# A change to a kernel

A Trainium2 kernel in Tile for eight cores. Each change is traced through the code before it is run; then its result is given, and at the end why.

## The inputs

From the reference program:

~~~python
kernel_name = 'mk_flamingo_gated_d1_seqx_r4_7792cc'
~~~

The reference program's inputs, by name, type and shape, before any split over the cores:

~~~text
x: bfloat16 [16, 128, 1024]
ctx_4096: bfloat16 [16, 128, 1024]
g_xattn: bfloat16 [1]
g_ffn: bfloat16 [1]
L0_xattn_Wq: bfloat16 [1024, 1024]
L0_xattn_Wk: bfloat16 [1024, 256]
L0_xattn_Wv: bfloat16 [1024, 256]
L0_xattn_Wo: bfloat16 [1024, 1024]
L0_ffn_W_gate: bfloat16 [2752, 1024]
L0_ffn_W_up: bfloat16 [2752, 1024]
L0_ffn_W_down: bfloat16 [1024, 2752]
~~~

## The kernel

This version passes the check below.

~~~python
from contextlib import ExitStack
from concourse import bass, mybir
from concourse.libnrt import (
    PhysicalAddress,
    get_dma_mask_from_physical,
    logical_to_physical_core_id,
)
BF = mybir.dt.bfloat16
F32 = mybir.dt.float32
AF = mybir.ActivationFunctionType
ALU = mybir.AluOpType
AX = mybir.AxisListType
ET = mybir.EngineType
GROUPS = [list(range(8))]
ALL8 = ("core_a", "core_b", "hbm")
FS = 344
ROWS = [128, 128, 88]
ORDER = [(b, hq, p) for hq in range(2) for b in range(2) for p in range(2)]
N_ARMS = 512
ORDER_OF_WORK = """
pm0 pm1 A0 A2 R0 Q3a Q1a R2 Q3b Q1b Qc3a C0 A1 Qc1a B0 Q0a R1 m0 Q2a f06 X0 A3 f02 e0 B1 Q2b R3
Q0b m1 Qc2a C1 f04 Qc0a X1 f00 A6 f03 e1 B3 V0a R6 V0b m3 A5 f05 Vc0 C3 R5 X3 D1 e3 D0 r1 r0 B5
E1 A4 m5 C5 E0 X5 R4 B6 V1a m6 e5 V1b f13 B4 T00 m4 f07 Vc1 C4 A7 f01 t00a X4 f15 B2 D5 e4 R7
W000 m2 D4 r5 C2 E5 X2 r4 f14 B7 D3 e2 E4 W001 f11 T01 f16 m7 C6 C7 t01a f10 X6 X7 r3 D2 E3 e7
W002 r2 E2 W003 f12 e6 T10 x00 D7 W010 f17 D6 W011 t10v r6 r7 W012 E6 E7 W013 y00 T11 W110 x01
t11a W100 y01 W101 g0 W102 s0 W103 a0 W111 x10 W112 Y01 y10 Y00 z01a W113 z00v S5 S4 x11 G1 y11
G0 g1 s1 S4ca G2 a1 S5ca Y11 Y10 z11a G3 z10v
"""
EPS = 1e-5
LAST = [(0, 0, [512]), (0, 512, [512]), (1, 0, [256]), (1, 256, [256]), (1, 512, [256]), (1, 768, [128, 128])]
def input_shard_spec():
    return {
        "x": (ALL8, None, None),
        "ctx_4096": (ALL8, None, None),
        "L0_ffn_W_gate": (ALL8, None),
        "L0_ffn_W_up": (ALL8, None),
        "L0_ffn_W_down": (ALL8, None),
    }
def kernel(tc, ins, outs):
    nc = tc.nc
    x, ctx = ins["x"], ins["ctx_4096"]
    wq, wk, wv, wo = (ins["L0_xattn_W" + c] for c in "qkvo")
    wg, wu, wd = (ins["L0_ffn_W_" + c] for c in ("gate", "up", "down"))
    out = outs[0]
    with (
        tc.sbuf_pool(name="big", bufs=1) as big,
        tc.sbuf_pool(name="small", bufs=1) as small,
        tc.sbuf_pool(name="rot", bufs=2) as rot,
        ExitStack() as stack,
    ):
        body(tc, nc, stack, big, small, rot, x, ctx, wq, wk, wv, wo, wg, wu, wd,
             ins["g_xattn"], ins["g_ffn"], out)
def body(tc, nc, stack, big, small, rot, x, ctx, wq, wk, wv, wo, wg, wu, wd, g1, g2, out):
    pe, dve, act, pool, sp = nc.tensor, nc.vector, nc.scalar, nc.gpsimd, nc.sync
    def at(shape, off, name, dt=BF):
        return big.tile(shape, dt, name=name, offset=off)
    OW = [0, 32768, 65536]
    ctx_s = at([128, 2, 1024], 69632, "ctx_s")
    ctxT = at([128, 8, 256], 73728, "ctxT")
    xn = at([128, 2, 1024], 77824, "xn")
    xnT = at([128, 8, 256], 81920, "xnT")
    wk_s = at([128, 8, 256], 88064, "wk_s")
    wv_s = at([128, 8, 256], 92160, "wv_s")
    wq_r = at([128, 8, 1024], 49152, "wq_r")
    wq_s = at([128, 8, 2, 4, 4, 32], 96256, "wq_s")
    wo_s = at([128, 8, 1024], 112640, "wo_s")
    ngu = [at([128, 2, -(-n // 32), 256], 135168 + 4096 * i, f"ngu{i}") for i, n in enumerate(ROWS)]
    ndr = at([128, 8, 88], 150528, "ndr")
    sgu = [at([128, 16 * n], 151936 + 4096 * i, f"sgu{i}") for i, n in enumerate(ROWS)]
    sd = at([128, 22, 128], 163456, "sd")
    x_s = at([128, 2, 1024], 169088, "x_s")
    qT = at([128, 2, 2, 4, 128], 173184, "qT")
    kT = at([128, 2, 256], 177280, "kT")
    V = at([128, 2, 8, 34], 178304, "V")
    x1 = at([128, 2, 1024], 187648, "x1", F32)
    act.preload_act_table_set("natural_log_exp_and_others")
    gb = small.tile([128, 2], BF, name="gb")
    act.dma_start(out=gb[:, 0:1], in_=g1[None, :].to_broadcast([128, 1]))
    act.dma_start(out=gb[:, 1:2], in_=g2[None, :].to_broadcast([128, 1]))
    for b in range(2):
        sp.dma_start(out=x_s[:, b, :], in_=x[b])
    for b in range(2):
        sp.dma_start(out=ctx_s[:, b, :], in_=ctx[b])
    sp.dma_start(out=wk_s[:], in_=wk[:, :].rearrange("(k p) n -> p k n", p=128))
    wqv = wq[:, :].rearrange("(k p) n -> p k n", p=128)
    for i, ks in ((0, slice(0, 4)), (0, slice(4, 8)), (1, slice(0, 8))):
        sp.dma_start(out=wq_r[:, ks, i * 512:(i + 1) * 512], in_=wqv[:, ks, i * 512:(i + 1) * 512])
    sp.dma_start(out=wv_s[:], in_=wv[:, :].rearrange("(k p) n -> p k n", p=128))
    def blocks(i):
        if i < 2:
            return [(64 * c + 32 * i, 32 * c) for c in range(4)]
        return [(256, 0), (288, 32), (312, 56)]
    def load_share(i):
        for j, src in enumerate((wg, wu)):
            for c, (row, _) in enumerate(blocks(i)):
                sp.dma_start(out=ngu[i][:, j, c, :],
                             in_=src[row:row + 32, :].rearrange("f (q e) -> q f e", q=4))
    load_share(0)
    wdv = wd[:, :].rearrange("d (r f) -> d r f", f=FS)
    sp.dma_start(out=ndr[:], in_=wdv[:, :, 256:344])
    wov = wo[:, :].rearrange("(k p) n -> p k n", p=128)
    for ks in (slice(0, 4), slice(4, 8)):
        sp.dma_start(out=wo_s[:, ks, :], in_=wov[:, ks, :])
    load_share(1)
    load_share(2)
    ident = small.tile([128, 128], BF, name="ident")
    pool.memset(ident[:], 0.0)
    pool.affine_select(out=ident[:], in_=ident[:], compare_op=ALU.not_equal, fill=1.0,
                       base=0, pattern=[[-1, 128]], channel_multiplier=1)
    eps = small.tile([128, 1], F32, name="eps")
    dve.memset(eps[:], EPS)
    dve.memset(V[:, :, :, 32:33], 1.0)
    mbuf = [small.tile([128, 4, 32], BF, name=f"mbuf{u}") for u in range(8)]
    for u in range(8):
        (pool if u > 1 else dve).memset(mbuf[u][:], 0.0)
    N = {}
    def stats(src, b, i, tag):
        if ("st", tag, b) not in N:
            N["st", tag, b] = rot.tile([128, 2, 6], F32, name="st" + tag)
        dve.bn_stats(out=N["st", tag, b][:, i, :], in_=src[:, b, i * 512:(i + 1) * 512])
    def aggr(b, tag):
        mv = N["mv", tag, b] = rot.tile([128, 2], F32, name="mv" + tag)
        dve.bn_aggr(out=mv[:], in_=N["st", tag, b][:].rearrange("p a c -> p (a c)"))
    def rstd(b, tag):
        mv = N["mv", tag, b]
        rs = N["rs", tag, b] = rot.tile([128, 1], F32, name="rs" + tag)
        act.activation(out=rs[:], in_=mv[:, 1:2], func=AF.Ln, bias=eps[:])
        act.activation(out=rs[:], in_=rs[:], func=AF.Exp, scale=-0.5)
    def apply(src, dst, b, tag):
        dve.tensor_scalar(out=dst[:, b, :], in0=src[:, b, :], scalar1=N["mv", tag, b][:, 0:1],
                          scalar2=N["rs", tag, b][:], op0=ALU.subtract, op1=ALU.mult)
    def half_transposed(src, dst, b, c, copy):
        t = pt([128, 4, 128], BF)
        for k in range(4 * c, 4 * c + 4):
            cols = (src[:, b, :].rearrange("p (d k) -> p k d", k=8)[:, k, :] if src is x2n
                    else src[:, b, k * 128:(k + 1) * 128])
            pe.transpose(t[:, k % 4, :], cols, ident[:])
        copy(out=dst[:, 4 * c:4 * c + 4, b * 128:(b + 1) * 128], in_=t[:])
    def transposed(src, dst, b, copies=(dve.tensor_copy, act.copy)):
        for c, copy in enumerate(copies):
            half_transposed(src, dst, b, c, copy)
    attn = at([128, 2, 1024], 199936, "attn")
    attnT = at([128, 8, 256], 69632, "attnT")
    x2n = at([128, 2, 1024], 88064, "x2n")
    x2nT = at([128, 8, 256], 195840, "x2nT")
    tg = small.tile([128, 2], F32, name="tg")
    WGU = [at([128, 8, 2, 8, n], OW[i], f"WGU{i}") for i, n in enumerate(ROWS)]
    WD = [at([128, 8, 11, 128], (88064, 112640)[i], f"WD{i}") for i in range(2)]
    pp = stack.enter_context(tc.psum_pool(name="pp", bufs=3))
    pw = stack.enter_context(tc.psum_pool(name="pw", bufs=1))
    early = tc.psum_pool(name="early", bufs=4)
    pools = [early.__enter__()]
    def pt(shape, dt=F32):
        return pools[-1].tile(shape, dt, name="p")
    idle = small.tile([128, 512], BF, name="idle")
    dve.memset(idle[:], 0.0)
    def warm(n, t=None):
        t = t or pt([128, 512])
        for _ in range(n):
            pe.matmul(t[:], lhsT=idle[:, 0:128], rhs=idle[:], start=True, stop=True)
    with tc.manual_schedule(engines={ET.PE, ET.DVE, ET.Activation}):
        warm(8)
        sel = small.tile([128, 4, 128], BF, name="sel")
        sel1 = small.tile([128, 4], F32, name="sel1")
        dve.tensor_reduce(out=sel1[:], in_=ident[:].rearrange("p (h r) -> p r h", h=4)[:, 0:4, :],
                          axis=AX.X, op=ALU.add)
        dve.tensor_copy(out=sel[:], in_=sel1[:].unsqueeze(2).to_broadcast([128, 4, 128]))
        def k_proj(hq):
            t = pt([128, 256])
            for k in range(8):
                pe.matmul(t[:], lhsT=wk_s[:, k, hq * 128:(hq + 1) * 128], rhs=ctxT[:, k, :],
                          start=k == 0, stop=k == 7)
            act.copy(out=kT[:, hq, :], in_=t[:])
        def v_proj(b, hq):
            t = pt([128, 128])
            for k in range(8):
                pe.matmul(t[:], lhsT=ctxT[:, k, b * 128:(b + 1) * 128], rhs=wv_s[:, k, hq * 128:(hq + 1) * 128],
                          start=k == 0, stop=k == 7)
            act.copy(out=V[:, b, 4 * hq:4 * hq + 4, 0:32], in_=t[:].rearrange("p (h d) -> p h d", d=32))
        for b in range(2):
            stats(x_s, b, 0, "a")
            stats(x_s, b, 1, "a")
            if b:
                transposed(ctx_s, ctxT, 0)
            aggr(b, "a")
            rstd(b, "a")
        apply(x_s, xn, 0, "a")
        transposed(ctx_s, ctxT, 1)
        apply(x_s, xn, 1, "a")
        transposed(xn, xnT, 0)
        k_proj(0)
        transposed(xn, xnT, 1)
        k_proj(1)
        gf = small.tile([128, 2], F32, name="gf")
        dve.tensor_scalar(out=gf[:], in0=gb[:], scalar1=20.0, scalar2=-20.0, op0=ALU.min, op1=ALU.max)
        act.activation(out=gf[:], in_=gf[:], func=AF.Exp, scale=2.0)
        dve.tensor_scalar(out=gf[:], in0=gf[:], scalar1=1.0, scalar2=None, op0=ALU.add)
        dve.reciprocal(out=gf[:], in_=gf[:])
        dve.tensor_scalar(out=tg[:], in0=gf[:], scalar1=-2.0, scalar2=1.0, op0=ALU.mult, op1=ALU.add)
        def q_permute(hq, ks, gs=range(4)):
            src = wq_r[:, ks, hq * 512:(hq + 1) * 512].rearrange(
                "p k (h g d) -> p k h g d", h=4, g=4)
            for g in gs:
                (dve if g < 2 else pool).tensor_copy(
                    out=wq_s[:, ks, hq, g, :, :], in_=src[:, :, :, g, :])
        def q_proj(hq, g):
            t = pt([128, 256])
            for k in range(8):
                pe.matmul(t[:], lhsT=wq_s[:, k, hq, g, :, :].rearrange("p h d -> p (h d)"),
                          rhs=xnT[:, k, :], start=k == 0, stop=k == 7)
                if k == 3:
                    yield
            (act.copy if g % 2 or hq else dve.tensor_copy)(
                out=qT[:, hq, :, g, :], in_=t[:].rearrange("p (b q) -> p b q", b=2))
            yield
        def flip_gu(i, j, only=None):
            n = ROWS[i]
            rows = sgu[i][:, 0:16 * n].rearrange("p (j k f) -> p j k f", j=2, k=8)
            src = ngu[i][:, j].rearrange("p c (d k) -> p c k d", k=8)
            for c, (_, f) in enumerate(blocks(i)):
                if only in (None, c):
                    dve.transpose(out=rows[:, j, :, f:f + 32], in_=src[:, c, :, :])
        def load_d():
            view = wd[:, :].rearrange("(a c) (r f) -> a c r f", c=4, f=FS)
            for q in range(4):
                sp.dma_start(out=ndm[32 * q:32 * q + 32], in_=view[:, :, :, 64 * q:64 * q + 64])
        def flip_d(i, c):
            dve.transpose(out=sd[:, 8 * i:8 * i + 8, :].rearrange("p r (a c) -> p c r a", c=4)[:, c],
                          in_=ndm[:, c, :, 32 * i:32 * i + 32])
        def spread(qs):
            t = pt([128, 128 * len(qs)], BF)
            for n, q in enumerate(qs):
                c = (q - 16) * 128 if q < 21 else 576
                pe.transpose(t[:, n * 128:(n + 1) * 128],
                             ndr[:].rearrange("p r f -> p (r f)")[:, c:c + 128], ident[:])
            copy = (yield) or act.copy
            copy(out=sd[:, qs[0]:qs[-1] + 1, :], in_=t[:].rearrange("p (n c) -> p n c", c=128))
            yield
        def send_gu(*pieces):
            send([(WGU[i][:].rearrange("p r j k f -> p r (j k f)"), sgu[i][:, 0:16 * ROWS[i]])
                  for i in pieces])
        def send(pairs):
            views = [(d, s_) for d, s_ in pairs]
            with tc.collective(replica_groups=GROUPS, shared_outs=[d for d, _ in views],
                               sems=len(views)) as cc:
                incs = [cc.remote_dma_broadcast_einops(d, s_, remote_sem=cc.sems[n],
                                                       repeat="R p c -> S p R c")
                        for n, (d, s_) in enumerate(views)]
                for n, (d, _) in enumerate(views):
                    cc.wait_inc(cc.sems[n], incs[n], acquire=[d])
        def gate_up(t, lhs, cols):
            for gu in range(2):
                for k in range(8):
                    pe.matmul(t[:, gu, cols], lhsT=lhs(gu, k),
                              rhs=x2nT[:, k, cols], start=k == 0, stop=k == 7)
        def piece(i, q):
            return lambda gu, k: WGU[i][:, q, gu, k, :]
        ps_pool = tc.psum_pool(name="ps", bufs=2)
        if True:
            U = {}
            def parts(u):
                b, hq, p = ORDER[u]
                hs = [2 * p, 2 * p + 1]
                return b, hq, p, hs, [slice(32 * h, 32 * h + 32) for h in hs]
            def A(u):
                b, hq, p, hs, prs = parts(u)
                s = ps.tile([128, 2, 512], F32, name="s")
                for g in range(4):
                    for i, pr in enumerate(prs):
                        pe.matmul(s[:, i, g * 128:(g + 1) * 128], lhsT=qT[pr, hq, b, g, :],
                                  rhs=kT[pr, hq, b * 128:(b + 1) * 128],
                                  start=True, stop=True, tile_position=(pr.start, 0))
                U[u, "s"] = s
            def R(u):
                b, hq, p, hs, prs = parts(u)
                s = U[u, "s"]
                dve.tensor_reduce(out=mbuf[u][:, hs[0]:hs[0] + 2, 0:4],
                                  in_=s[:].rearrange("p h (g k) -> p h g k", g=4),
                                  axis=AX.X, op=ALU.max, negate=True)
            def B(u):
                mt = pt([128, 128], BF)
                pe.transpose(mt[:], mbuf[u][:].rearrange("p a c -> p (a c)"), ident[:])
                U[u, "mt"] = mt
            def m(u):
                mt = U[u, "mt"]
                mT = rot.tile([128, 128], BF, name="mT")
                act.copy(out=mT[:], in_=mt[:])
                U[u, "m"] = mT
            def C(u):
                b, hq, p, hs, prs = parts(u)
                st_ = U[u, "st"] = ps.tile([128, 2, 512], F32, name="s")
                for i, pr in enumerate(prs):
                    pe.matmul(st_[:, i, :], lhsT=kT[pr, hq, b * 128:(b + 1) * 128],
                              rhs=qT[pr, hq, b, :, :].rearrange("p g q -> p (g q)"),
                              start=True, stop=False, tile_position=(pr.start, 0))
            def X(u):
                b, hq, p, hs, prs = parts(u)
                mT, st_ = U[u, "m"], U[u, "st"]
                for g in range(4):
                    for i, pr in enumerate(prs):
                        pe.matmul(st_[:, i, g * 128:(g + 1) * 128], lhsT=sel[pr, g, :],
                                  rhs=mT[pr, :], start=False, stop=g == 3,
                                  tile_position=(pr.start, 0))
            def e(u):
                st_ = U[u, "st"]
                P = at([128, 2, 4, 128], 179392 + 2048 * (u % 4), f"P{u}")
                act.activation(out=P[:].rearrange("p h g q -> p h (g q)"), in_=st_[:],
                               func=AF.Exp, scale=32.0 ** -0.5)
                U[u, "P"] = P
            def O(u):
                if (u, "o") not in U:
                    U[u, "o"] = pt([128, 512])
                return U[u, "o"][:, 0:264].rearrange("p (e d) -> p e d", d=33)
            def D(u):
                b, hq, p, hs, prs = parts(u)
                P = U[u, "P"]
                o = O(u)
                for e in range(8):
                    pe.matmul(o[:, e, :], lhsT=P[:, e // 4, e % 4, :],
                              rhs=V[:, b, hq * 4 + hs[e // 4], 0:33], start=True, stop=True)
            def r(u):
                o = O(u)
                rc = U[u, "rc"] = rot.tile([128, 8], F32, name="rc")
                dve.reciprocal(out=rc[:], in_=o[:, :, 32])
            def E(u):
                b, hq, p, hs, prs = parts(u)
                o, rc = O(u), U[u, "rc"]
                c0 = hq * 512 + p * 256
                dve.tensor_tensor(
                    out=attn[:, b, c0:c0 + 256].rearrange("p (e d) -> p e d", d=32),
                    in0=o[:, :, 0:32], in1=rc[:].unsqueeze(2).to_broadcast([128, 8, 32]),
                    op=ALU.mult)
            def wo_tile(b, f):
                if b == f:
                    return pw.tile([128, 512], F32, name="w")[:]
                return ps.tile([128, 2, 512], F32, name="s")[:, 0, :]
            def W(b, f, n):
                if n == 0:
                    U[b, f, "w"] = wo_tile(b, f)
                for k in (2 * n, 2 * n + 1):
                    pe.matmul(U[b, f, "w"], lhsT=attnT[:, k, b * 128:(b + 1) * 128],
                              rhs=wo_s[:, k, f * 512:(f + 1) * 512], start=k == 0, stop=k == 7)
            def x(b, f):
                sl = slice(f * 512, (f + 1) * 512)
                dve.scalar_tensor_tensor(out=x1[:, b, sl], in0=U[b, f, "w"], scalar=tg[:, 0:1],
                                         in1=x_s[:, b, sl], op0=ALU.mult, op1=ALU.add)
            def V_(b, n):
                if n == 0:
                    U[b, "v"] = pt([128, 256])
                for k in range(4 * n, 4 * n + 4):
                    pe.matmul(U[b, "v"][:], lhsT=ctxT[:, k, b * 128:(b + 1) * 128], rhs=wv_s[:, k, :],
                              start=k == 0, stop=k == 7)
            def Vc(b):
                act.copy(out=V[:, b, :, 0:32], in_=U[b, "v"][:].rearrange("p (h d) -> p h d", d=32))
            def Q(g, n):
                if n == 0:
                    U[g, "q"] = pt([128, 256])
                for k in range(4 * n, 4 * n + 4):
                    pe.matmul(U[g, "q"][:], lhsT=wq_s[:, k, 1, g, :, :].rearrange("p h d -> p (h d)"),
                              rhs=xnT[:, k, :], start=k == 0, stop=k == 7)
            def Qc(g, copy):
                copy(out=qT[:, 1, :, g, :], in_=U[g, "q"][:].rearrange("p (b q) -> p b q", b=2))
            def T(src, dst, b, c):
                t = U[b, c, "t"] = pt([128, 4, 128], BF)
                for k in range(4 * c, 4 * c + 4):
                    cols = (src[:, b, :].rearrange("p (d k) -> p k d", k=8)[:, k, :] if src is x2n
                            else src[:, b, k * 128:(k + 1) * 128])
                    pe.transpose(t[:, k % 4, :], cols, ident[:])
            def tc_(dst, b, c, copy):
                copy(out=dst[:, 4 * c:4 * c + 4, b * 128:(b + 1) * 128], in_=U[b, c, "t"][:])
            def run(steps):
                for f in steps:
                    next(f)
            q0 = [q_proj(0, g) for g in range(4)]
            q_permute(0, slice(0, 4))
            run([q0[0], q0[1], q0[2]])
            q_permute(0, slice(4, 8))
            run([q0[0], q0[1], q0[2]])
            run([q0[3], q0[3]])
            early.__exit__(None, None, None)
            pools.append(pp)
            ps = ps_pool.__enter__()
            left = {0: 8, 1: 8}
            def flip(i, k):
                flip_gu(i, k // 4, k % 4)
                left[i] -= 1
                if not left[i]:
                    send_gu(i)
            S = {4: spread([16, 17, 18, 19]), 5: spread([20, 21])}
            first, pf = [], None
            engine = {"a": act.copy, "v": dve.tensor_copy}
            for op in ORDER_OF_WORK.split():
                c, arg = op[0], op[1:]
                if op in ("pm0", "pm1"):
                    q_permute(1, slice(0, 8), (0, 2, 3) if op == "pm0" else (1,))
                elif c in "ARBmCXeDrE":
                    {"A": A, "R": R, "B": B, "m": m, "C": C, "X": X, "e": e, "D": D, "r": r, "E": E}[c](int(arg))
                elif op[:2] == "Vc":
                    Vc(int(op[2]))
                elif c == "V":
                    V_(int(op[1]), "ab".index(op[2]))
                elif op[:2] == "Qc":
                    Qc(int(op[2]), engine[op[3]])
                elif c == "Q":
                    Q(int(op[1]), "ab".index(op[2]))
                elif c in "TY":
                    T(*((attn, attnT) if c == "T" else (x2n, x2nT)), int(op[1]), int(op[2]))
                elif c in "tz":
                    tc_(attnT if c == "t" else x2nT, int(op[1]), int(op[2]), engine[op[3]])
                elif c == "W":
                    W(*map(int, arg))
                elif c == "x":
                    x(*map(int, arg))
                elif c == "y":
                    stats(x1, int(op[1]), int(op[2]), "b")
                elif c == "g":
                    aggr(int(arg), "b")
                elif c == "s":
                    rstd(int(arg), "b")
                elif c == "a":
                    apply(x1, x2n, int(arg), "b")
                elif c == "f":
                    flip(*map(int, arg))
                elif c == "S":
                    if len(op) == 2:
                        next(S[int(op[1])])
                    else:
                        S[int(op[1])].send(engine[op[3]])
                elif c == "G":
                    if pf is None:
                        ps_pool.__exit__(None, None, None)
                        pf = stack.enter_context(tc.psum_pool(name="pf", bufs=4))
                    first.append(pf.tile([128, 2, 256], F32, name="f"))
                    gate_up(first[-1], piece(0, len(first) - 1), slice(0, 128))
        hT = at([128, 22, 256], 173184, "hT")
        pool.memset(hT[0:64, 21, :], 0.0)
        def swish(t, j):
            gs = rot.tile([128, 256], BF, name="gs", bufs=3)
            act.activation(out=gs[:], in_=t[:, 0, :], func=AF.Silu)
            dve.tensor_tensor(out=hT[:, j, :], in0=gs[:], in1=t[:, 1, :], op=ALU.mult)
        for q in range(4):
            gate_up(first[q], piece(0, q), slice(128, 256))
            swish(first[q], q)
            if q < 2:
                flip_gu(2, q)
        send_gu(2)
        WH = at([128, 8, 1408], 137216, "WH")
        def gather_rest(gu, ks):
            src = WGU[2][:, :, gu, ks, :].rearrange("p r k f -> p k r f")
            dve.tensor_copy(out=WH[:, ks, 640 * gu:640 * gu + 616].rearrange("p k (r f) -> p k r f", f=88),
                            in_=src[:, :, 0:7, :])
            dve.tensor_copy(out=WH[:, ks, 640 * gu + 616:640 * gu + 640], in_=src[:, :, 7, 0:24])
            dve.tensor_copy(out=WH[:, ks, 1280 + 64 * gu:1344 + 64 * gu], in_=src[:, :, 7, 24:88])
        ndm = at([128, 4, 8, 64], 151936, "ndm")
        load_d()
        for i in range(2):
            for q in range(0 if i else 4, 8):
                t = pf.tile([128, 2, 256], F32, name="f")
                gate_up(t, piece(i, q), slice(0, 256))
                swish(t, 8 * i + q)
                if i == 1 and q < 4:
                    flip_d(q // 2, 2 * q % 4)
                    flip_d(q // 2, 2 * q % 4 + 1)
                    if q == 3:
                        send([(WD[h][:].rearrange("p r j w -> p r (j w)"),
                               sd[:, 11 * h:11 * h + 11, :].rearrange("p j w -> p (j w)")) for h in range(2)])
                if i == 1 and 3 <= q < 7:
                    for gu in range(2):
                        gather_rest(gu, slice(2 * q - 6, 2 * q - 4))
        for q in range(5):
            t = pf.tile([128, 2, 256], F32, name="f")
            gate_up(t, lambda gu, k: WH[:, k, 640 * gu + 128 * q:640 * gu + 128 * q + 128], slice(0, 256))
            swish(t, 16 + q)
        t = pf.tile([128, 256], F32, name="f")
        for k in range(8):
            pe.matmul(t[:], lhsT=WH[:, k, 1280:1408], rhs=x2nT[:, k, :], start=k == 0, stop=k == 7)
        gs = rot.tile([128, 256], BF, name="gs", bufs=3)
        act.activation(out=gs[64:128, :], in_=t[0:64, :], func=AF.Silu)
        dve.tensor_tensor(out=hT[64:128, 21, :], in0=gs[64:128, :], in1=t[64:128, :], op=ALU.mult)
    outv = out[:, :, :].rearrange("(r b) p d -> b p r d", b=2)
    off, rv, ys = 0, [], []
    for n, (b, c0, widths) in enumerate(LAST):
        w = sum(widths)
        rv.append(at([128, 8, w], 16 * off, f"rv{n}"))
        ys.append(at([128, w], 169088 + 2 * off, f"y{n}"))
        off += w
    with tc.collective(replica_groups=GROUPS, shared_outs=[r[:] for r in rv],
                       sems=sum(len(ws) for _, _, ws in LAST)) as cc:
        sems = iter(cc.sems)
        for n, (b, c0, widths) in enumerate(LAST):
            lo, used = 0, []
            for w in widths:
                cols = slice(lo, lo + w)
                t = pt([128, w])
                c = c0 + lo
                for j in range(22):
                    pe.matmul(t[:], lhsT=hT[:, j, b * 128:(b + 1) * 128],
                              rhs=WD[j // 11][:, c // 128:(c + w) // 128, j % 11, :],
                              start=j == 0, stop=j == 21)
                dve.scalar_tensor_tensor(out=ys[n][:, cols], in0=t[:], scalar=tg[:, 1:2],
                                         in1=x1[:, b, c:c + w], op0=ALU.mult, op1=ALU.add)
                used.append(next(sems))
                lo += w
                store = outv[b][:, :, c0:c0 + lo] if lo == sum(widths) else None
                gather(tc, nc, cc, used, ys[n], rv[n], cols, store)
def lanes(arm, rank):
    base = arm.logical - arm.logical % 8
    src, to = (logical_to_physical_core_id(base + r, arm.node_id_4, trn_type="TRN2")
               for r in (rank, 0))
    return PhysicalAddress.from_phys(to), get_dma_mask_from_physical(src, to)
def gather(tc, nc, cc, sems, y, rv, cols, store):
    for arm in tc.SwitchCoreId([ET.Pool, ET.SP], n=N_ARMS):
        rank = arm.logical % 8
        if rank:
            pa, mask = lanes(arm, rank)
            cc.remote_dma(rv[:, rank, cols], y[:, cols], remote_sem=sems[-1], pid=pa.pnc,
                          routing_id=pa.rid, dma_engine_mask=mask)
        elif store is not None:
            cc.wait_entry_barrier(synchronizes=[rv[:]])
            nc.sync.dma_start(out=store[:, 0, :], in_=y[:])
            total = sum(lanes(arm, r)[1].bit_count() for r in range(1, 8))
            for sem in sems:
                cc.wait_inc(sem, total, acquire=[rv[:]])
            nc.sync.dma_start(out=store[:, 1:8, :], in_=rv[:, 1:8, :])
~~~

## The check

Each version is built for the chip and then run in the instruction-level simulator with its race detector on. The run must end, and the outputs must be finite and agree with the reference within bounds. A version can fail by a data race, a semaphore race, a deadlock, NaN or inf, wrong values, a read of memory that it has not written, or a refusal by the build. The simulator fills memory that was never written with NaN and refuses most reads of bytes that still belong to an earlier tile. Tile gives a tile its slot at its first write; tiles of one tag take their slots in the order in which the code first writes them, while other ready work may be reordered; a deadlock over slots is found when the kernel is built.

## Change 1, to the kernel above

~~~diff
--- before.py
+++ after.py
@@ -18,13 +18,13 @@
 ORDER = [(b, hq, p) for hq in range(2) for b in range(2) for p in range(2)]
 N_ARMS = 512
 ORDER_OF_WORK = """
-pm0 pm1 A0 A2 R0 Q3a Q1a R2 Q3b Q1b Qc3a C0 A1 Qc1a B0 Q0a R1 m0 Q2a f06 X0 A3 f02 e0 B1 Q2b R3
-Q0b m1 Qc2a C1 f04 Qc0a X1 f00 A6 f03 e1 B3 V0a R6 V0b m3 A5 f05 Vc0 C3 R5 X3 D1 e3 D0 r1 r0 B5
-E1 A4 m5 C5 E0 X5 R4 B6 V1a m6 e5 V1b f13 B4 T00 m4 f07 Vc1 C4 A7 f01 t00a X4 f15 B2 D5 e4 R7
-W000 m2 D4 r5 C2 E5 X2 r4 f14 B7 D3 e2 E4 W001 f11 T01 f16 m7 C6 C7 t01a f10 X6 X7 r3 D2 E3 e7
-W002 r2 E2 W003 f12 e6 T10 x00 D7 W010 f17 D6 W011 t10v r6 r7 W012 E6 E7 W013 y00 T11 W110 x01
-t11a W100 y01 W101 g0 W102 s0 W103 a0 W111 x10 W112 Y01 y10 Y00 z01a W113 z00v S5 S4 x11 G1 y11
-G0 g1 s1 S4ca G2 a1 S5ca Y11 Y10 z11a G3 z10v
+pm0 Q0a A3 A0 Q0b pm1 Q1a Q1b R3 B3 A2 Qc0a Q2a R0 Qc1a B0 Q2b C0 R2 m0 X0 A1 m3 Q3a Q3b Qc2a B2
+f05 f03 e0 C3 X3 R1 Qc3a A4 B1 V0a V0b f06 f00 e3 A5 R4 C1 m1 X1 m2 B4 f04 Vc0 D0 V1a R5 A6 e1
+C2 X2 r0 E0 m4 B5 D1 V1b R6 C4 X4 e2 C5 r1 f13 Vc1 B6 E1 m5 D3 T00 X5 f01 e4 A7 f07 f02 r3 m6 D4
+t00v W000 e5 E3 D5 D2 W001 C6 R7 C7 r4 r5 E4 B7 E5 T01 X6 r2 m7 X7 E2 T10 t01v W002 W003 f16 e6
+D6 W010 W011 f15 f12 e7 D7 W012 W013 f17 x00 t10a W110 f10 r6 y00 r7 E6 E7 T11 W100 W101 x01 y01
+t11a W102 W103 W111 W112 g0 f14 s0 f11 a0 Y01 Y00 W113 S5 x10 y10 z01a S4 z00v G1 G0 G3 x11 S4ca
+y11 g1 S5cv s1 a1 Y11 Y10 G2 z11a z10a
 """
 EPS = 1e-5
 LAST = [(0, 0, [512]), (0, 512, [512]), (1, 0, [256]), (1, 256, [256]), (1, 512, [256]), (1, 768, [128, 128])]
@@ -185,18 +185,18 @@
             aggr(b, "a")
             rstd(b, "a")
         apply(x_s, xn, 0, "a")
+        gf = small.tile([128, 2], F32, name="gf")
+        dve.tensor_scalar(out=gf[:], in0=gb[:], scalar1=20.0, scalar2=-20.0, op0=ALU.min, op1=ALU.max)
+        act.activation(out=gf[:], in_=gf[:], func=AF.Exp, scale=2.0)
         transposed(ctx_s, ctxT, 1)
         apply(x_s, xn, 1, "a")
         transposed(xn, xnT, 0)
+        dve.tensor_scalar(out=gf[:], in0=gf[:], scalar1=1.0, scalar2=None, op0=ALU.add)
+        dve.reciprocal(out=gf[:], in_=gf[:])
+        dve.tensor_scalar(out=tg[:], in0=gf[:], scalar1=-2.0, scalar2=1.0, op0=ALU.mult, op1=ALU.add)
         k_proj(0)
         transposed(xn, xnT, 1)
         k_proj(1)
-        gf = small.tile([128, 2], F32, name="gf")
-        dve.tensor_scalar(out=gf[:], in0=gb[:], scalar1=20.0, scalar2=-20.0, op0=ALU.min, op1=ALU.max)
-        act.activation(out=gf[:], in_=gf[:], func=AF.Exp, scale=2.0)
-        dve.tensor_scalar(out=gf[:], in0=gf[:], scalar1=1.0, scalar2=None, op0=ALU.add)
-        dve.reciprocal(out=gf[:], in_=gf[:])
-        dve.tensor_scalar(out=tg[:], in0=gf[:], scalar1=-2.0, scalar2=1.0, op0=ALU.mult, op1=ALU.add)
         def q_permute(hq, ks, gs=range(4)):
             src = wq_r[:, ks, hq * 512:(hq + 1) * 512].rearrange(
                 "p k (h g d) -> p k h g d", h=4, g=4)
~~~

### Trace

1. The hunks in order.
 - `ORDER_OF_WORK` is replaced. It touches PSUM tags `p` (`pp`, 3 slots), `s` (`ps`, 2 slots of two banks), `w` (`pw`, 1 slot) and the switch to `pf`. It also touches rotating tags `mT` and `rc` (2 slots each), the fixed-offset tiles `P{u}`, `attn`, `attnT`, `x1`, `x2n`, `x2nT`, `sgu`, `sd`, and when `send_gu(0)` and `send_gu(1)` are traced.
 - The first two `gf` operations move ahead of `transposed(ctx_s, ctxT, 1)`.
 - The last three, ending in `tg`, move ahead of `k_proj(0)`.
 - The old block is deleted.

2. Is every operation still present exactly once? A, R, B, m, C, X, e, D, r and E each cover 0 to 7. Q and Qc cover 0 to 3, with both halves. V0 and V1 have a, b and Vc. W has four parts for each of (0,0), (0,1), (1,0), (1,1). There are four T, four Y, four x, four y, and g, s, a for both batches. Flips are f05 f03 f06 f00 f04 f01 f07 f02 and f13 f16 f15 f12 f17 f10 f14 f11. `left[0]` reaches 0 at f02 and `left[1]` at f11, so each send is traced once. G1 G0 G3 G2 ignore their numbers: `piece(0, len(first) - 1)` gives 0 to 3, so `first[3]` exists later. The set is complete.

3. Are the hq=1 projections fed? `pm0` writes g = 0, 2, 3, before `Q0a`. `pm1` writes g = 1 before `Q1a`. Both precede Q2 and Q3. `Qc0a`, `Qc1a`, `Qc2a`, `Qc3a` all precede `A4`, the first unit with hq = 1. A3, A0, A2, A1 read hq = 0, complete before the loop. The first half closes on that order.

4. Tag `s`, two slots. A3 and A0 fill it; R3 frees A3 before A2; R0 frees A0 before C0; R2 before A1. Then e0 precedes C3, R1 precedes A4, e3 precedes A5, R4 precedes C1, R5 precedes A6, e1 precedes C2. R6 precedes C4, e2 precedes C5, e4 precedes A7, e5 precedes C6, R7 precedes C7. `W010` allocates after e6 with st7 live, giving two. `W100` allocates after e7 with w01 live, again two. The count never reaches three.

5. Tag `p`, three slots. Start: q0, q1, mt3 are three; `Qc0a` frees one before `Q2a`, and `Qc1a` one before `B0`. m0 and m3 leave q2; Q3a makes two; Qc2a then B2 makes q3, mt2. Qc3a, B1, V0a give mt2, mt1, v0. m1 and m2 precede B4; Vc0 precedes D0; V1a makes mt4, o0, v1.
 Middle: E0 and m4 leave v1; B5 and D1 make three; Vc1 frees one before B6. E1 and m5 leave mt6; D3 and T00 make three; m6 precedes D4. t00v and E3 leave o4; D5 and D2 make o4, o5, o2. E4 precedes B7, E5 precedes T01, m7 and E2 precede T10.
 End: t01v leaves t10, D6 and D7 make three, and t10a, E6, E7 free them before T11. After t11a, Y01, Y00, S5 are three; z01a precedes S4; z00v, S4ca and S5cv precede Y11 and Y10. At every allocation a slot is freed by an operation earlier in the code, so in-order queues form no cycle here.

6. Tag `w`: `W000` takes the bank, `x00` reads it after `W003`, and only then does `W110` take it. `x11` follows `W113`. Accumulation across W110 to W113 has interleaved work, but no other tile sits in that bank.

7. Rotating tags. Each mT pair: m0/X0, m3/X3, m1/X1, m2/X2, m4/X4, m5/X5, m6/X6, m7/X7; m3 follows X0, and m5 follows X4, with m6 after X5 and m7 after X6. For rc, r4 and r5 are both live, E4 and E5 come before r2; r6 and r7 are freed by E6 and E7. Two slots suffice.

8. Can a `P` slot be overwritten? The offset is `2048 * (u % 4)`. D0 precedes e4, D1 precedes e5, D2 (late, line 4) precedes e6, D3 precedes e7. D2 is the tight one, and e6 still follows it. The ones column and `Vc0` precede D0; `Vc1` precedes D3, the first batch-1 unit.

9. Does attention output reach the transposes? T00 needs E0, E1; T01 needs E4, E5; T10 needs E2, E3; T11 needs E6, E7. All hold, E2 immediately before T10. W002 follows t01v, W110 follows t10a, W102 and W112 follow t11a. W000 and W001 read chunks 0 to 3 after t00v.

10. Masks and maxima: each B follows its R, each X follows its m and C. B2 closes line 1 after R2; B5 follows R5. Row tiles: A, C and X send head i to bank i, so the two row tiles of a unit hit separate banks. The Trainium skill warns that two row tiles writing one bank collide; here a new unit in a slot waits for the earlier DVE or ACT reader, which itself followed the earlier matmuls.

11. Normalisation and the pool switch: y00 follows x00, and y01, g0, s0, a0 follow x00 and x01. x10 precedes y10, and x10 and x11 precede y11, g1, s1, a1. At G1 `ps_pool.__exit__` runs: w01 and w10 have been read by x01 and x10, so none is awaiting a later read. G1 reads `x2nT` columns 0:128 after z01a and z00v. The remaining columns are read after the loop, behind z11a and z10a. `first` tiles hold completed sums, and a later `start` clears bits rather than data, as the Trainium skill has it.

12. `S5cv`: index 3 is `v`, so `dve.tensor_copy` moves bf16 PSUM to `sd[:, 20:22]`; VectorE may read PSUM. Spread 5 has transposed both tiles before its yield.

13. Could `send_gu(1)` land on live bytes? `WGU1` spans 32768 to 65536, over `wq_r` from 49152. Its last readers are pm0 and pm1, near the start, and `shared_outs` remains. `WGU0` covers no earlier tile. Early flips only wait for SP loads that wait on no compute.

14. `gf`: gb arrives by DMAs before first use. ACT Exp sits between the clamp and the +1 in both order and data, and its table is the preloaded exp/log one. `tg` is first read at x00. The `gf` steps are still min/max, exp, add, reciprocal, affine.

15. Forecast: no fault found. The riskiest access is e6 writing `P6` over `P2` with D2 delayed, closed by D2 preceding e6; next is G1 taking the `ps` banks, closed by x10 before it. A pass is expected.

Verdict before the run: it passes the check (chance of passing: 95 in 100).

### Result

The version passed the check.

## Why change 1 passed

A near version read memory that it had not written, or went out of bounds:

~~~text
concourse.bass_interp.WorkerFailure: Worker process crashed during simulation: 1 (exit code 1), 2 (exit code 1), 3 (exit code 1), 4 (exit code 1), 5 (exit code 1), 6 (exit code 1), 7 (exit code 1), 8 (exit code 1)
Worker 1 raised RuntimeError: Attempt to read data for sbuf tensor wq_s_110 (id: 13) accessed memory that's uninitialized
(The other workers' errors are in this exception's `raised`, and on stderr.)
~~~

From that version to this one:

~~~diff
--- before.py
+++ after.py
@@ -19,11 +19,11 @@
 N_ARMS = 512
 ORDER_OF_WORK = """
-pm1 Q1a A0 A1 Q1b Q2a Q3a pm0 R1 Qc1a R0 A2 Q2b B0 Q3b C0 R2 m0 X0 A3 Qc2a B1 f05 Qc3a Q0a Q0b
-f04 R3 e0 C1 m1 X1 f02 Qc0a A5 B3 V0a B2 V0b f06 e1 A4 R5 C3 m3 X3 B5 m2 f01 Vc0 D0 D1 f03 R4 m5
-V1a C2 e3 A7 X2 V1b r0 r1 E0 B4 E1 T00 R7 e2 C5 A6 X5 m4 Vc1 B7 D2 f13 t00a D3 W000 f00 f07 e5
-C4 X4 R6 C7 m7 X7 B6 r2 r3 E2 D5 W001 E3 e4 D4 C6 f15 r5 f14 m6 X6 T10 e7 E5 r4 E4 T01 W010 D7
-f10 e6 f12 t01v W002 t10a D6 W003 W011 W012 W013 f16 r7 E7 f17 r6 E6 T11 W100 x00 W110 W101 y00
-x01 t11a W102 W103 W111 W112 y01 g0 f11 s0 a0 Y01 Y00 W113 S4 x10 y10 z01a S5 z00v G3 G1 G2 x11
-y11 g1 s1 S5ca a1 Y10 S4ca Y11 G0 z10a z11v
+pm0 Q0a A3 A0 Q0b pm1 Q1a Q1b R3 B3 A2 Qc0a Q2a R0 Qc1a B0 Q2b C0 R2 m0 X0 A1 m3 Q3a Q3b Qc2a B2
+f05 f03 e0 C3 X3 R1 Qc3a A4 B1 V0a V0b f06 f00 e3 A5 R4 C1 m1 X1 m2 B4 f04 Vc0 D0 V1a R5 A6 e1
+C2 X2 r0 E0 m4 B5 D1 V1b R6 C4 X4 e2 C5 r1 f13 Vc1 B6 E1 m5 D3 T00 X5 f01 e4 A7 f07 f02 r3 m6 D4
+t00v W000 e5 E3 D5 D2 W001 C6 R7 C7 r4 r5 E4 B7 E5 T01 X6 r2 m7 X7 E2 T10 t01v W002 W003 f16 e6
+D6 W010 W011 f15 f12 e7 D7 W012 W013 f17 x00 t10a W110 f10 r6 y00 r7 E6 E7 T11 W100 W101 x01 y01
+t11a W102 W103 W111 W112 g0 f14 s0 f11 a0 Y01 Y00 W113 S5 x10 y10 z01a S4 z00v G1 G0 G3 x11 S4ca
+y11 g1 S5cv s1 a1 Y11 Y10 G2 z11a z10a
 """
 EPS = 1e-5
~~~

The place most easily broken is the hq=1 half of `wq_s`. `Q` reads `wq_s[:, k, 1, g, :, :]`, and only `pm0` (g = 0, 2, 3) and `pm1` (g = 1) write it. Here the table opens `pm0 Q0a A3 A0 Q0b pm1 Q1a Q1b`, with `Q2a` and `Q3a` later, so every group is written in program order before its matmuls. The dependency on the DVE or Pool copies therefore exists.

The near version opens `pm1 Q1a A0 A1 Q1b Q2a Q3a pm0`. `Q1a` is fed, but `Q2a` reads g = 2 and `Q3a` reads g = 3 before `pm0` has been traced. The message says `wq_s` "accessed memory that's uninitialized". It names neither group nor instruction; in the order of the code `Q2a` is the first to read a group not yet written. The deciding rule, from the code and the language's dependency tracking, is that a read waits only for writes traced before it. A later writer cannot feed it.

Other limits also hold in the new order. Tag `s` never has more than two live tiles, tag `p` never more than three. `D2` comes before `e6` reuses the bytes of `P2`, and `x10` before `G1` closes `ps_pool`. `tg` is complete before `x00`.

The trace in hindsight. The forecast was right. Step 3 decided it: it placed `pm0` before `Q0a`, `pm1` before `Q1a`, and both before Q2 and Q3. The near version keeps `pm1` before `Q1a` and `pm0` before `Q0a`, but lacks `pm0` before `Q2a` and `Q3a`. Recounting gives 8 flips for each of pieces 0 and 1, ending at `f02` and `f11`. It also gives peaks of two `s` tiles and three `p` tiles, `WGU1` at 32768 to 65536, and D2 ahead of e6. The last step called e6 over `P2` the riskiest access; the near run failed at `wq_s`, which step 3 had already closed. The pass settles the doubts about slots, the `P` overlay, the pool switch and the moved gate arithmetic in the simulator. No chip run is given.

To carry over. When a hand-written order table is replaced, list for each permuted weight group which entry writes it and confirm that entry stands before the first matmul reading that group, group by group, before counting slots and overlaid bytes.
